# A change to a kernel

A Trainium2 kernel in raw Bass. Each change is traced through the code before it is run; then its result is given, and at the end why.

## The inputs

From the reference program:

~~~python
kernel_name = 'mk_perceiver_d2_seqx_r4_9baca3'
~~~

The reference program's inputs, by name, type and shape:

~~~text
x: float32 [1, 128, 256]
ctx_1024: float32 [1, 12544, 256]
mask_BxSxS2_bf1: bool [1, 128, 12544]
L0_xattn_Wq: float32 [256, 256]
L0_xattn_Wkv: float32 [256, 512]
L0_xattn_Wo: float32 [256, 256]
L0_attn_Wq: float32 [256, 768]
L0_attn_Wk: float32 [256, 768]
L0_attn_Wv: float32 [256, 1536]
L0_attn_Wg: float32 [256, 1536]
L0_attn_Wo: float32 [1536, 256]
L0_attn_conv_q: float32 [768, 4]
L0_attn_conv_k: float32 [768, 4]
L0_attn_conv_v: float32 [1536, 4]
L0_attn_Wgk: float32 [256, 12]
L0_attn_Wb: float32 [256, 12]
L0_attn_b_b: float32 [12]
L0_attn_A_log: float32 [12]
L0_attn_dt_bias: float32 [12]
L0_attn_g_norm_weight: float32 [128]
L0_ffn_router_w: float32 [8, 256]
L0_ffn_router_b: float32 [8]
L0_ffn_expert_w: float32 [8, 256, 256]
L0_ffn_expert_b: float32 [8, 256]
L1_xattn_Wq: float32 [256, 256]
L1_xattn_bq: float32 [256]
L1_xattn_Wk: float32 [256, 256]
L1_xattn_bk: float32 [256]
L1_xattn_Wv: float32 [256, 256]
L1_xattn_bv: float32 [256]
L1_attn_Wqkv: float32 [768, 256]
L1_attn_Wout: float32 [256, 256]
L1_attn_Wgate: float32 [256, 256]
L1_attn_bgate: float32 [256]
L1_attn_decay_param: float32 [16]
L1_ffn_Wg: float32 [256, 8]
L1_ffn_bg: float32 [8]
L1_ffn_We: float32 [8, 256, 256]
L1_ffn_be: float32 [8, 256]
~~~

## The kernel

This version passes the check below. Parts that the changes do not touch are left out, as marked.

~~~python
from contextlib import ExitStack
import concourse.bass as bass
from concourse import mybir
F32 = mybir.dt.float32
BF16 = mybir.dt.bfloat16
U8 = mybir.dt.uint8
ALU = mybir.AluOpType
ACT = mybir.ActivationFunctionType
AX = mybir.AxisListType
P = 128
D = 256
DC = D // P
M = 12544
CT = 7
CH = CT * P
HT = (4, 3)
HW = (HT[0] * P, HT[1] * P)
HO = (0, HW[0])
HCH = CH // 2
NCH = M // CH
# ... lines 21 to 32 stand in the diff
VW = H1 * (D1 + 1) + D1 - 1
NH, DK, DV = 12, 64, 128
KB = NH * DK // P
VB = NH * DV // P
CB = 2 * KB + VB
TAPS = 4
GH = 4
NG = NH // GH
LEVELS = (1, 2, 4, 8, 16, 32, 64)
E = 8
HL, DL = 16, 16
def build(nc, a, out):
    sems = {}
    counts = {}
    ctx = ExitStack()
    def S(name):
        if name not in sems:
            sems[name] = nc.alloc_semaphore(name)
        return sems[name]
    def renew(keep):
        old = [sems.pop(name) for name in list(sems) if name not in keep]
        counts.clear()
        nc.clear_and_free_semaphores(old)
        with nc.Block() as block:
            @block.gpsimd
            def _(pool):
                pool.nop()
    def some(value):
        return not (isinstance(value, int) and value <= 0)
    def nth(name):
        counts[name] = counts.get(name, 0) + 1
        return counts[name]
    def bc(ap, axis, shape):
        return ap.unsqueeze(axis).to_broadcast(shape)
    def wcols(w, c=DC):
        return w.rearrange("(c p) n -> p c n", c=c)
    def sb(st, name, shape, dt=F32):
        return st.enter_context(nc.sbuf_tensor(name, shape, dt))
    def running_maximum(dve, x, c, s, mx, top, run, reads, steps):
        dve.wait_ge(S("smread" + x), reads * (c + 1))
        dve.tensor_reduce(top[:], mx[:], AX.X, ALU.max).then_inc(S("maxstep" + x), 1)
        dve.wait_ge(S("maxstep" + x), steps * c + 1)
        dve.tensor_tensor(run[:, s], run[:, 1 - s], top[:], ALU.max).then_inc(S("maxstep" + x), 1)
        dve.wait_ge(S("maxstep" + x), steps * c + 2)
    with ctx:
        psum = ctx.enter_context(nc.psum_tensor("bank", [P, 8, 512], F32))
        bank = [psum[:, i, :] for i in range(8)]
        bankb = [b.bitcast(BF16) for b in bank]
        keep = ctx.enter_context(ExitStack())
        xres = sb(keep, "xres", [P, D])
        ident = sb(keep, "ident", [P, P])
        identb = sb(keep, "identb", [P, P], BF16)
        onesb = sb(keep, "onesb", [P, P], BF16)
        tri = sb(keep, "tri", [P, P])
        below = sb(keep, "below", [P, P])
        mhalf = sb(keep, "mhalf", [P, NH])
# ... lines 89 to 118 left out
        ew = sb(keep, "ew", [P, E * DC, D])
# ... lines 120 to 128 left out
        def load_later_weights(eng, part):
            def get(dst, src):
                eng.dma_start(dst, src).then_inc(S("gw_in"), 16)
            if part == 0:
                get(Wc[:, :, 0:KB * P], wcols(a["L0_attn_Wq"]))
                get(Wc[:, :, KB * P:2 * KB * P], wcols(a["L0_attn_Wk"]))
            elif part == 1:
                get(Wc[:, :, 2 * KB * P:], wcols(a["L0_attn_Wv"]))
            elif part == 2:
                get(Wg[:], wcols(a["L0_attn_Wg"]))
            elif part == 3:
                get(Wo[:], wcols(a["L0_attn_Wo"], NH))
            elif part == 4:
                get(Wgb[:, :, 0:NH], wcols(a["L0_attn_Wgk"]))
                get(Wgb[:, :, NH:], wcols(a["L0_attn_Wb"]))
            elif part == 5:
                get(convw[:, 0:KB], wcols(a["L0_attn_conv_q"], KB))
                get(convw[:, KB:2 * KB], wcols(a["L0_attn_conv_k"], KB))
                get(convw[:, 2 * KB:], wcols(a["L0_attn_conv_v"], VB))
            elif part == 6:
                get(gbias[:, 0:NH], a["L0_attn_dt_bias"].partition_broadcast(P))
                get(gbias[:, NH:], a["L0_attn_b_b"].partition_broadcast(P))
                get(nA[:], a["L0_attn_A_log"].partition_broadcast(P))
                get(gnw[:], a["L0_attn_g_norm_weight"].partition_broadcast(P))
            elif part == 7:
                eng.dma_start(ew[:], a["L0_ffn_expert_w"].rearrange("e (c p) d -> p (e c) d", p=P)
                              ).then_inc(S("ew0_in"), 16)
        GW_LOADS = 14
        WEIGHT_PARTS = 8
        xa = ExitStack()
        Wo0 = sb(xa, "Wo0", [P, DC, D])
        run0 = sb(xa, "run0", [P, 2, H0])
        acc0 = sb(xa, "acc0", [P, H0, D0 + 1])
        o0 = sb(xa, "o0", [P, D])
        oT0 = sb(xa, "oT0", [P, DC, P])
        rd0 = sb(xa, "rd0", [P, H0])
        fl0 = sb(xa, "fl0", [P, H0])
        l0 = ExitStack()
        Wq0 = sb(l0, "Wq0", [P, DC, D])
        Wk0 = sb(l0, "Wk0", [P, DC, D])
        WTk = sb(l0, "WTk", [P, DC, D])
        Wv01 = sb(l0, "Wv01", [P, DC, 2, D])
        q0 = sb(l0, "q0", [P, DC, P])
        ctx0 = sb(l0, "ctx0", [P, 2, CT, D])
        ctxT0 = sb(l0, "ctxT0", [P, DC, CH])
        kT0 = sb(l0, "kT0", [P, DC, CH])
        v0 = sb(l0, "v0", [P, 2, CT, H0, D0])
        mask0 = sb(l0, "mask0", [P, 2, CH], U8)
        pen0 = sb(l0, "pen0", [P, CH], BF16)
        gate0 = sb(l0, "gate0", [P, 2])
        sc0 = sb(l0, "sc0", [P, 2, H0, CH])
        mx0 = sb(l0, "mx0", [P, H0, 2])
        top0 = sb(l0, "top0", [P, H0])
        neg0 = sb(l0, "neg0", [P, H0])
        dm0 = sb(l0, "dm0", [P, 2, H0])
        f0 = sb(l0, "f0", [P, 2, H0])
        den0 = sb(l0, "den0", [P, 2, H0, 2])
        pT0 = sb(l0, "pT0", [P, 2, H0 * P])
        ots0 = sb(l0, "ots0", [P, H0 // 2 * P])
        v1s = sb(l0, "v1s", [P, 2, CT, VW])
# ... lines 189 to 195 stand in the diff
        def chunk_of(c):
            return ctx_rows[bass.ds(c * CH, CH), :].rearrange("(t p) d -> p t d", p=P)
        with nc.Block() as block:
            @block.sync
            def _(sp):
                sp.dma_start(xres[:], a["x"].rearrange("b q d -> (b q) d")).then_inc(S("x_in"), 16)
                sp.dma_start(Wq0[:], wcols(a["L0_xattn_Wq"])).then_inc(S("wq0_in"), 16)
                for c in range(2):
                    sp.dma_start(ctx0[:, c], chunk_of(c)).then_inc(S(f"ctx0_{c}"), 16)
                    if c == 0:
                        sp.dma_start(Wk0[:], wcols(a["L0_xattn_Wkv"][:, 0:D])).then_inc(S("wk0_in"), 16)
                    sp.dma_start(mask0[:, c], mask_rows[:, c * CH:(c + 1) * CH]).then_inc(S(f"mask0_{c}"), 16)
                    if c == 0:
                        for k, name in ((1, "L1_xattn_Wk"), (2, "L1_xattn_Wv"), (0, "L1_xattn_Wq")):
                            sp.dma_start(raw1[:, k], wcols(a[name])).then_inc(S("raw1_in"), 16)
                        sp.dma_start(Wv01[:, :, 0, :], wcols(a["L0_xattn_Wkv"][:, D:2 * D])).then_inc(S("wv0_in"), 16)
                        sp.dma_start(b1[:, 0, :], a["L1_xattn_bq"].rearrange("(c p) -> p c", c=DC),
                                     allow_slow_non_contiguous=True).then_inc(S("b1_in"), 16)
                        for b in range(DC):
                            sp.dma_start(b1[:, 1, b:b + 1],
                                         a["L1_xattn_bk"][b * P:(b + 1) * P].rearrange("(h d one) -> d h one", d=D1, one=1),
                                         allow_slow_non_contiguous=True).then_inc(S("b1_in"), 16)
                sp.dma_start(Wo0[:], wcols(a["L0_xattn_Wo"])).then_inc(S("wo0_in"), 16)
            @block.gpsimd
            def _(pool):
                pool.memset(eps6[:], 1e-6).then_inc(S("eps6"), 1)
                pool.memset(mhalf[:], -0.5).then_inc(S("mhalf"), 1)
                pool.wait_ge(S("mhalf"), 1)
                pool.memset(ident[:], 0.0).then_inc(S("ident"), 1)
                pool.wait_ge(S("ident"), nth("ident"))
                pool.affine_select(out=ident[:], in_=ident[:], compare_op=ALU.not_equal, fill=1.0, base=0,
                                              pattern=[[-1, P]], channel_multiplier=1).then_inc(S("ident"), 1)
                pool.wait_ge(S("ident"), nth("ident"))
                ln_pool(pool, "ln0")
                pool.memset(acc0[:], 0.0).then_inc(S("acc0"), 1)
                pool.memset(run0[:], LOWEST).then_inc(S("run0_lowest"), 1)
                v = v1s[:].rearrange("p s t w -> p (s t) w")
                pool.memset(v[:, :, 0:H1 * (D1 + 1)].rearrange("p t (h d) -> p t h d", h=H1)[:, :, :, D1],
                            1.0).then_inc(S("v1_ones"), 1)
                pool.memset(v[:, :, H1 * (D1 + 1):], 0.0).then_inc(S("v1_ones"), 1)
            @block.vector
            def _(dve):
                dve.wait_ge(S("x_in"), 16)
                ln_dve(dve, "ln0")
                dve.wait_ge(S("q0_psum"), 1)
                dve.tensor_scalar(q0[:].rearrange("p b q -> p (b q)"), bank[1][:, 0:D], S0, None,
                                  ALU.mult).then_inc(S("q0"), 1)
            @block.tensor
            def _(pe):
                pe.wait_ge(S("ident"), 2)
                ln_pe(pe, "ln0", 0)
                pe.wait_ge(S("ln0_hT"), 1)
                pe.wait_ge(S("wq0_in"), 16)
                for b in range(DC):
                    for k in range(DC):
                        ins = pe.matmul(bank[1][:, b * P:(b + 1) * P], Wq0[:, k, b * P:(b + 1) * P], hT[:, k, :],
                                        start=(k == 0), stop=(k == DC - 1))
                ins.then_inc(S("q0_psum"), 1)
            @block.scalar
            def _(act):
                ln_act(act, "ln0", 0)
        SX, KV, PT, OT, OB = (0, 3), (1, 2), (4, 5), 6, 7
        TG = ((0, 0, 4), (1, 0, 4), (0, 4, 3), (1, 4, 3))
        PLAN0 = ((("T0", "T1"), ("T2", "T3")), (("K0", "K1"), ("K2", "K3")), (("S0", "S1"), ("J0", "S2", "S3")),
                 (("S4", "S5", "V0"), ("J1", "S6", "S7", "M0")), (("V1", "E0", "E1", "E2", "E3"), ("V2", "V3")),
                 (("J2",), ("V4", "V5")), (("V6", "F0"), ("J3",)))
        ALL0 = tuple(op for before, after in PLAN0 for op in before + after)
        PRO0 = ALL0[0:8] + ("W0",) + ALL0[8:]
        KVO = tuple(op for op in ALL0 if op[0] in "KJV")
        NKV = len(KVO)
        def kv_bank(op, s):
            return KV[(s + KVO.index(op)) % 2]
        def kv_done(op, c):
            return NKV * c + KVO.index(op) + 1
        def steps(eng, step, last):
            step(0, 0, 0)
            with eng.Fori(0, (NCH - 2) // 2) as i:
                step(i * 2 + 1, 1, i)
                step(i * 2 + 2, 0, i + 1)
            last(NCH - 1, 1, (NCH - 2) // 2)
        with nc.Block() as block:
            @block.gpsimd
            def _(pool):
                pool.tensor_copy(identb[:], ident[:]).then_inc(S("identb"), 1)
                pool.wait_ge(S("identb"), nth("identb"))
                pool.memset(onesb[:], 1.0).then_inc(S("onesb"), 1)
                pool.wait_ge(S("onesb"), nth("onesb"))
                pool.memset(tri[:], 1.0).then_inc(S("tri"), 1)
                pool.wait_ge(S("tri"), nth("tri"))
                pool.affine_select(out=tri[:], in_=tri[:], compare_op=ALU.is_ge, fill=0.0, base=0,
                                              pattern=[[1, P]], channel_multiplier=-1).then_inc(S("tri"), 1)
                pool.wait_ge(S("tri"), nth("tri"))
                pool.memset(below[:], 1.0).then_inc(S("below"), 1)
                pool.wait_ge(S("below"), nth("below"))
                pool.affine_select(out=below[:], in_=below[:], compare_op=ALU.is_gt, fill=0.0, base=0,
                                              pattern=[[-1, P]], channel_multiplier=1).then_inc(S("below"), 1)
                pool.wait_ge(S("below"), nth("below"))
                def parts(c, k):
                    half, b = k // 2, k % 2
# ... lines 295 to 302 stand in the diff
                    pool.wait_ge(S("k21"), 4 * c + k + 1)
                    pool.tensor_tensor(f, f, kh[:, 0, b], ALU.subtract).then_inc(S("kr1"), 1)
                    pool.wait_ge(S("kr1"), 4 * c + k + 1)
                    pool.tensor_tensor(kh[:, 2, b], f, kh[:, 1, b], ALU.subtract).then_inc(S("k31"), 1)
                for c in range(NCH):
                    for k in range(4):
                        parts(c, k)
            @block.sync
            def _(sp):
                def load(c, s):
                    if some(4 * (c - 1)):
                        sp.wait_ge(S("xp0"), 4 * (c - 1))
                    sp.dma_start(ctx0[:, s], chunk_of(c)).then_inc(S(f"ctx0_{s}"), 16)
                    if some(c - 1):
                        sp.wait_ge(S("pen0"), c - 1)
# ... lines 318 to 325 stand in the diff
                                 v1s[:, c % 2].rearrange("p t w -> p (t w)")).then_inc(S(f"vscr_{c % 2}"), 16)
                for c in range(NCH):
                    store_keys(c, 0)
                    store_values(c)
                    store_keys(c, 1)
                    if c + 2 < NCH:
                        load(c + 2, c % 2)
# ... lines 333 to 339 stand in the diff
                def kv_free(op, c):
                    i = KVO.index(op)
                    if some(NKV * c + i - 1):
                        pe.wait_ge(S("kvread0"), NKV * c + i - 1)
                def side(op, c, s, n):
                    k = int(op[1:])
                    if op[0] == "T":
                        if k == 0:
                            pe.wait_ge(S(f"ctx0_{s}"), 16 * n + 16)
                            if some(8 * c):
                                pe.wait_ge(S("smread0"), 8 * c)
                        if k >= 2:
                            pe.wait_ge(S("ctxT0"), 4 * c + k - 1)
                        h, t0, nt = TG[k]
                        for t in range(nt):
                            ins = pe.transpose(bank[SX[k % 2]][:, t * P:(t + 1) * P], ctx0[:, s, t0 + t, h * P:(h + 1) * P],
                                               ident[:])
                        ins.then_inc(S("xp0"), 1)
                    elif op[0] == "K":
                        half, b = k // 2, k % 2
                        if isinstance(c, int) and c == 0:
                            pe.wait_ge(S("wk0_in"), 16)
                        pe.wait_ge(S("ctxT0"), 4 * c + 2 * half + 2)
                        kv_free(op, c)
                        for i in range(DC):
                            ins = pe.matmul(bank[kv_bank(op, s)][:, 0:HCH], Wk0[:, i, b * P:(b + 1) * P],
                                            ctxT0[:, i, half * HCH:(half + 1) * HCH], start=(i == 0), stop=(i == DC - 1))
                        ins.then_inc(S("kv0"), 1)
                    elif op[0] == "W":
                        pe.wait_ge(S("raw1_in"), 48)
                        for w_, b in ((1, OT), (2, OB), (0, PT[0])):
                            for i in range(DC):
                                for o in range(DC):
                                    ins = pe.transpose(bank[b][:, (i * DC + o) * P:(i * DC + o + 1) * P],
                                                       raw1[:, w_, o, i * P:(i + 1) * P], ident[:])
                            ins.then_inc(S("WT1_psum"), 1)
                    elif op[0] == "J":
                        half, b = k // 2, k % 2
                        if isinstance(c, int) and c == 0 and k == 0:
                            pe.wait_ge(S("WT1"), 3)
                        kv_free(op, c)
                        for i in range(DC):
                            ins = pe.matmul(bank[kv_bank(op, s)][:, 0:HW[half]], WTk[:, i, b * P:(b + 1) * P],
                                            ctxT0[:, i, HO[half]:HO[half] + HW[half]], start=(i == 0), stop=(i == DC - 1))
                        ins.then_inc(S("kv0"), 1)
                    elif op[0] == "S":
                        if isinstance(c, int) and c == 0:
                            pe.wait_ge(S("q0"), 1)
                        half, h = k // H0, k % H0
                        pe.wait_ge(S("kvread0"), kv_done(f"K{2 * half + h // 2}", c))
                        if k == 0:
                            pe.wait_ge(S("ctxT0"), 4 * c + 4)
                        if k >= 2:
                            pe.wait_ge(S("smread0"), 8 * c + k - 1)
                        r = slice(h % 2 * D0, (h % 2 + 1) * D0)
                        pe.matmul(bank[SX[k % 2]][:, 0:HCH], q0[r, h // 2, :],
                                  kT0[r, h // 2, half * HCH:(half + 1) * HCH],
                                  start=True, stop=True).then_inc(S("sm0"), 1)
                    elif op[0] == "V":
# ... lines 399 to 406 left out
                def turn_exps(c, s, t):
                    pe.wait_ge(S("exp0"), 8 * c + (4 if (t + 1) * P <= HCH else 8))
                    if some(CT * c + t - 1):
# ... lines 410 to 414 left out
                def values(c, s, t):
                    pe.wait_ge(S("pT0"), CT * c + t + 1)
                    if t == 0:
                        if some(c):
# ... lines 419 to 446 left out
                turn(NCH - 1)
            @block.vector
            def _(dve):
                def side(op, c, s, n):
                    k = int(op[1:])
                    if op[0] == "T":
                        h, t0, nt = TG[k]
                        dve.wait_ge(S("xp0"), 4 * c + k + 1)
                        if some(NKV * c):
# ... lines 456 to 458 left out
                    elif op[0] == "S":
                        half, h = k // H0, k % H0
                        dve.wait_ge(S("sm0"), 8 * c + k + 1)
                        if k == 0:
                            dve.wait_ge(S("pen0"), c + 1)
                            if some(CT * (c - 1)):
# ... lines 465 to 471 left out
                    elif op[0] == "M":
                        running_maximum(dve, "0", c, s, mx0, top0, run0, 8, 2)
                        if some(8 * c):
                            dve.wait_ge(S("exp0"), 8 * c)
                        dve.tensor_scalar(neg0[:], run0[:, s], -1.0, None, ALU.mult).then_inc(S("neg0"), 1)
                        if some(c - 1):
# ... lines 478 to 495 left out
                def penalty(c, s, n):
                    dve.wait_ge(S(f"mask0_{s}"), 16 * n + 16)
                    if some(8 * c):
# ... lines 499 to 520 left out
            def _(act):
                def side(op, c, s, n):
                    k = int(op[1:])
                    if op[0] == "K":
                        half, b = k // 2, k % 2
                        act.wait_ge(S("kv0"), kv_done(op, c))
                        if some(8 * c):
# ... lines 528 to 530 left out
                    elif op[0] == "W":
                        act.wait_ge(S("WT1_psum"), 1)
                        act.copy(WTk[:].rearrange("p k (b d h) -> p (k b) h d", b=DC, d=D1),
                                 bank[OT].rearrange("p (kb h d) -> p kb h d", kb=DC * DC, d=D1)).then_inc(S("WT1"), 1)
# ... lines 535 to 538 left out
                    elif op[0] == "J":
# ... lines 540 to 543 left out
                        if some(4 * c + k - 1):
                            act.wait_ge(S("k31"), 4 * c + k - 1)
                        act.activation(kf[:, k % 2, 0:HW[half]], bank[kv_bank(op, s)][:, 0:HW[half]], ACT.Identity,
                                       bias=b1[:, 1, b:b + 1]).then_inc(S("kvread0"), 1)
                    elif op[0] == "V":
                        act.wait_ge(S("kv0"), kv_done(op, c))
                        if some(CT * (c - 1)):
                            act.wait_ge(S("pv0"), CT * (c - 1))
                        if k == 0:
                            if isinstance(c, int) and c == 0:
                                act.wait_ge(S("v1_ones"), 2)
                            if some(16 * n):
                                act.wait_ge(S(f"vscr_{s}"), 16 * n)
                        act.copy(v0[:, s, k], bank[kv_bank(op, s)][:, 0:D].rearrange("p (h d) -> p h d", h=H0))
                        act.copy(v1s[:, s, k, 0:H1 * (D1 + 1)].rearrange("p (h d) -> p h d", h=H1)[:, :, 0:D1],
                                 bank[kv_bank(op, s)][:, D:2 * D].rearrange("p (h d) -> p h d", h=H1)
                                 ).then_inc(S("kvread0"), 1)
                    elif op[0] == "E":
                        exps(c, s, 0, k)
                    elif op[0] == "F":
# ... lines 564 to 570 left out
                def take_exps(c, s, t):
                    act.wait_ge(S("pt0"), CT * c + t + 1)
                    if some(CT * c + t - 1):
# ... lines 574 to 594 left out
        half = sb(gd, "half", [P, 2])
# ... lines 596 to 612 left out
        at = sb(gd, "at", [P, NH, P])
# ... lines 614 to 624 left out
        with nc.Block() as block:
            @block.gpsimd
            def _(pool):
# ... lines 628 to 631 left out
                for n, z in enumerate(LEVELS):
# ... lines 633 to 672 left out
                for n in range(1, len(LEVELS)):
                    pool.wait_ge(S("AT"), NG)
                    if some(NG * (n - 2)):
# ... lines 676 to 685 left out
            def _(dve):
# ... lines 687 to 760 left out
                    dve.tensor_tensor(at[:, hb(g)], b4(5 + g), DT[:, hb(g)], ALU.mult).then_inc(S("at"), 1)
# ... lines 762 to 790 left out
                    dve.tensor_tensor(oh[:, hb(g)], oh[:, hb(g)], bc(ss[:, hb(g)], 2, [P, GH, DV]), ALU.mult).then_inc(S("on"), 1)
# ... lines 792 to 795 left out
            def _(act):
# ... lines 797 to 814 left out
                for k, b in enumerate((6, 0, 1)):
# ... lines 816 to 820 left out
                for k, b in enumerate((5, 6, 0, 2, 3, 4)):
# ... lines 822 to 857 left out
            def _(pe):
# ... lines 859 to 887 left out
                for g, b in enumerate((6, 0, 1)):
# ... lines 889 to 897 left out
                for g, b in enumerate((5, 6, 0)):
                    pe.matmul(bank[b][:], tri[:], R[:, 1, hb(g)].rearrange("p h t -> p (h t)"), start=True,
                              stop=True).then_inc(S("dsum"), 1)
                for g, b in enumerate((2, 3, 4)):
# ... lines 902 to 911 left out
                for g in range(NG):
                    if some(g):
                        pe.wait_ge(S("rs"), g)
                    heads(g, g, lambda h: kz[:, h], kn, "KK")
                for g in range(NG):
                    pe.wait_ge(S("A"), g + 1)
                    if some(g - 1):
# ... lines 919 to 928 left out
                for n in range(1, len(LEVELS) - 1):
                    pe.wait_ge(S("Am"), n)
                    for g in range(NG):
                        pe.wait_ge(S("XU"), 2 * NG + 2 * (g + 1))
                        if some(NG * (n - 2) + g + 1):
                            pe.wait_ge(S("X"), NG * (n - 2) + g + 1)
                        if some(NG * (n - 2) + g + 1):
# ... lines 936 to 969 left out
        def experts(tag, router, router_rows, router_bias, expert_bias, top, last, loads=None, clears=None):
# ... lines 971 to 995 left out
            with nc.Block() as block:
                @block.sync
                def _(sp):
                    if router_rows:
                        sp.dma_start(rw[:], router).then_inc(S(n("rw_in")), 16)
                    else:
                        sp.dma_start(rwT[:], wcols(router)).then_inc(S(n("rw_in")), 16)
# ... lines 1003 to 1011 left out
                def _(pool):
# ... lines 1013 to 1018 left out
                def _(pe):
                    def expert(i):
                        if i >= 2:
                            pe.wait_ge(S(n("eT")), i - 1)
                        for k in range(DC):
                            for c in range(DC):
                                ins = pe.transpose(bank[3 + i % 2][:, (k * DC + c) * P:(k * DC + c + 1) * P],
                                                   ew[:, i * DC + c, k * P:(k + 1) * P], ident[:])
# ... lines 1027 to 1052 left out
                def _(act):
# ... lines 1054 to 1071 left out
                def _(dve):
# ... lines 1073 to 1088 left out
                            dve.wait_ge(S(n("step")), nth(n("step")))
                        dve.tensor_scalar(eq[:], lg[:], best[:, 0:1], None, ALU.is_ge).then_inc(S(n("step")), 1)
                        dve.wait_ge(S(n("step")), nth(n("step")))
                        dve.tensor_tensor(eq[:], eq[:], order[:], ALU.mult).then_inc(S(n("step")), 1)
                        dve.wait_ge(S(n("step")), nth(n("step")))
                        dve.tensor_reduce(best[:], eq[:], AX.X, ALU.max).then_inc(S(n("step")), 1)
                        dve.wait_ge(S(n("step")), nth(n("step")))
                        dve.tensor_scalar(pick[:], eq[:], best[:, 0:1], None, ALU.is_ge).then_inc(S(n("step")), 1)
                        dve.wait_ge(S(n("step")), nth(n("step")))
                        if r:
                            dve.tensor_tensor(chosen[:], chosen[:], pick[:], ALU.add).then_inc(S(n("step")), 1)
                            dve.wait_ge(S(n("step")), nth(n("step")))
                        else:
                            dve.tensor_copy(chosen[:], pick[:]).then_inc(S(n("step")), 1)
                            dve.wait_ge(S(n("step")), nth(n("step")))
                    dve.wait_ge(S(n("ex")), 1)
                    dve.tensor_tensor(wt[:], ex[:], chosen[:], ALU.mult).then_inc(S(n("step")), 1)
                    dve.wait_ge(S(n("step")), nth(n("step")))
                    dve.tensor_reduce(total[:], ex[:] if top == 1 else wt[:], AX.X, ALU.add).then_inc(S(n("step")), 1)
                    dve.wait_ge(S(n("step")), nth(n("step")))
                    dve.reciprocal(total[:], total[:]).then_inc(S(n("step")), 1)
                    dve.wait_ge(S(n("step")), nth(n("step")))
                    dve.tensor_scalar(wt[:], wt[:], total[:, 0:1], None, ALU.mult).then_inc(S(n("wt")), 1)
                    dve.wait_ge(S(n("wt")), nth(n("wt")))
                    for e in range(E):
                        dve.wait_ge(S(n("y")), e // 2 + 1)
                        dve.scalar_tensor_tensor(out=xres[:], in0=bank[(5, 6, 7, 0)[e // 2]][:, (e % 2) * D:(e % 2 + 1) * D],
                                                     scalar=wt[:, e:e + 1], in1=xres[:], op0=ALU.mult, op1=ALU.add).then_inc(S(n("step")), 1)
                        dve.wait_ge(S(n("step")), nth(n("step")))
                    dve.wait_ge(S(n("bias_psum")), 1)
                    dve.tensor_tensor(xres[:], xres[:], bank[2][:, 0:D], ALU.add).then_inc(S(n("x")), 1)
                    dve.wait_ge(S(n("x")), nth(n("x")))
            mo.close()
        lw = ExitStack()
        lraw = sb(lw, "lraw", [P, 10, D])
        xb = ExitStack()
        acc1 = sb(xb, "acc1", [P, H1, D1 + 1])
        bv1 = sb(xb, "bv1", [P, D])
        rd1 = sb(xb, "rd1", [P, H1])
        o1 = sb(xb, "o1", [P, D])
        l1 = ExitStack()
        R1, PR = 3, 6
        qrows = sb(l1, "qrows", [KONES, 2, H1, P], BF16)
        krows = [sb(l1, f"krows{half}", [KONES, R1, H1, HW[half]], BF16) for half in range(2)]
        v1 = sb(l1, "v1", [P, R1, CT, VW])
        mx1 = sb(l1, "mx1", [P, 2, H1])
        run1 = sb(l1, "run1", [P, 2, H1])
        dm1 = sb(l1, "dm1", [P, 2, H1])
        f1 = sb(l1, "f1", [P, 2, H1])
        HP = 32
        neg1 = sb(l1, "neg1", [P, H1])
        n31 = sb(l1, "n31", [P, 3, HP], BF16)
        n3T1 = sb(l1, "n3T1", [3 * HP, 2, P], BF16)
        p1 = sb(l1, "p1", [P, PR, GH * P])
        ots1 = sb(l1, "ots1", [P, GH * P])
        qscr = nc.dram_tensor("qscr", (3, D, P), BF16).ap()
# ... lines 1145 to 1166 stand in the diff
            sp.dma_start(bv1[:], a["L1_xattn_bv"].partition_broadcast(P)).then_inc(S("bv1_in"), 16)
        def l1_clears(pool):
# ... lines 1169 to 1174 stand in the diff
        SM1, ST1, OT1 = (0, 2), (4, 5, 6), 7
        UNITS = CT * H1 // GH
        PAIRS = UNITS // 2
        SPLIT = 8
        PLAN1 = (
            ("S8",), ("S9", "R"), ("S10", "S11"), ("S12",), ("S13",), ("S14",), ("S15",),
            ("S0",), ("M", "S1"), ("S2",), ("S3",), ("S4",), ("S5", "S6"), ("S7",))
        def plan1(c, p):
            for op in PLAN1[p]:
                if op == "R":
                    if c > 0:
                        yield "R", c - 1, 0
                elif op == "M":
                    if c + 1 < NCH:
                        yield "M", c + 1, 0
                else:
                    h = int(op[1:])
                    d = c + 1 + (h < SPLIT)
                    if d < NCH:
                        yield "S", d, h
        PRO1 = tuple(("S", 0, h) for h in range(H1)) + (("S", 1, 0), ("M", 0, 0)) + tuple(("S", 1, h) for h in range(1, SPLIT))
        SMSEQ = PRO1 + tuple(op for c in range(NCH) for p in range(PAIRS) for op in plan1(c, p)) + (("R", NCH - 1, 0),)
        SMPOS = {op: i for i, op in enumerate(SMSEQ)}
        def sm_bank(op):
            return SM1[SMPOS[op] % 2]
        def krow(h):
            return h % (P // D1) * DC + h // (P // D1)
        with nc.Block() as block:
            @block.sync
            def _(sp):
                def rows(c):
                    sp.wait_ge(S("n3T1"), c + 1)
# ... lines 1207 to 1212 stand in the diff
                sp.wait_ge(S("qscr"), 16)
                for j in range(NJ):
                    sp.dma_start(qrows[j * D1:(j + 1) * D1, 0],
# ... lines 1216 to 1226 stand in the diff
                        gather(sp, c + 2, 1)
                        sp.wait_ge(S("pv1"), UNITS * c)
                        fetch_values(sp, c + 2)
                    if c + 1 < NCH:
                        rows(c + 1)
# ... lines 1232 to 1237 stand in the diff
            @block.tensor
            def _(pe):
                def sm_free(op):
                    i = SMPOS[op] - 2
                    if i >= 0:
                        kind, c, h = SMSEQ[i]
                        if kind == "S":
                            pe.wait_ge(S("smread1"), H1 * c + h + 1)
                        elif kind == "M":
                            pe.wait_ge(S("n3T1"), c + 1)
                        else:
                            pe.wait_ge(S("acc1"), 2 * c + 3)
                def score(c, h):
# ... lines 1251 to 1257 stand in the diff
                                        krows[half][0:KROWS, r, krow(h), :], start=True, stop=True)
                    ins.then_inc(S("sm1"), 1)
                def turn_maximum(c):
                    pe.wait_ge(S("n31"), c + 1)
                    sm_free(("M", c, 0))
                    pe.transpose(bankb[sm_bank(("M", c, 0))][0:3 * HP, 0:P], n31[:].rearrange("p k h -> p (k h)"),
                                 identb[:]).then_inc(S("mt1"), 1)
                def turn(c):
                    pe.wait_ge(S("ots1"), c + 1)
                    sm_free(("R", c, 0))
                    b = sm_bank(("R", c, 0))
                    for j in range(4):
                        ins = pe.transpose(bank[b][:, j * P:(j + 1) * P], ots1[:, j * P:(j + 1) * P], ident[:])
                    ins.then_inc(S("ob1"), 1)
                def side(kind, c, h):
                    if kind == "S":
                        score(c, h)
                    elif kind == "M":
                        turn_maximum(c)
                    else:
                        turn(c)
# ... lines 1279 to 1286 stand in the diff
                    if some(g - 2):
                        pe.wait_ge(S("exp1"), g - 2)
                    half = t // HT[0]
                    cols = slice((t - half * HT[0]) * P, (t - half * HT[0] + 1) * P)
                    for i in range(GH):
                        h = GH * j + i
                        ins = pe.matmul(bank[ST1[g % 3]][:, i * P:(i + 1) * P], krows[half][:, c % R1, krow(h), cols],
                                        qrows[:, c % 2, h, :], start=True, stop=True)
                    ins.then_inc(S("st1"), 1)
                def values(c, u):
                    t, j, g = u // 4, u % 4, UNITS * c + u
                    pe.wait_ge(S("exp1"), g + 1)
                    if u == 0:
                        if some(c):
                            pe.wait_ge(S("ots1"), c)
                        pe.wait_ge(S(f"v1_{c % R1}"), 16 * (c // R1 + 1))
                    for i in range(GH):
                        h = GH * j + i
                        ins = pe.matmul(bank[OT1][32 * i:32 * i + 32, j * P:(j + 1) * P],
                                        v1[:, c % R1, t, h * (D1 + 1):h * (D1 + 1) + 32],
                                        p1[:, g % PR, i * P:(i + 1) * P],
                                        start=(u == 0), stop=(t == CT - 1), skip_group_check=True)
                    ins.then_inc(S("pv1"), 1)
                ln_pe(pe, "ln2", 4)
                pe.wait_ge(S("ln2_hT"), 1)
                for b in range(DC):
                    for i in range(DC):
                        ins = pe.matmul(bank[5][:, b * P:(b + 1) * P], WTq[:, i, b * P:(b + 1) * P],
                                        hT[:, i, :], start=(i == 0), stop=(i == DC - 1))
                ins.then_inc(S("q1_psum"), 1)
                pe.wait_ge(S("qrows_in"), 16 * NJ)
                for op in PRO1:
                    side(*op)
                scores(0, 0)
                scores(0, 1)
                for c in range(NCH):
                    for p in range(PAIRS):
                        if p + 1 < PAIRS:
                            scores(c, 2 * p + 2)
                            scores(c, 2 * p + 3)
                        elif c + 1 < NCH:
                            scores(c + 1, 0)
                            scores(c + 1, 1)
                        for op in plan1(c, p):
                            side(*op)
                        values(c, 2 * p)
                        values(c, 2 * p + 1)
                turn(NCH - 1)
            @block.vector
            def _(dve):
                def query():
                    dve.wait_ge(S("q1_psum"), 1)
                    for b in range(DC):
                        dve.tensor_scalar(qf[:, b], bank[5][:, b * P:(b + 1) * P], b1[:, 0, b:b + 1], S1,
                                                    ALU.add, ALU.mult).then_inc(S("qf"), 1)
                        dve.wait_ge(S("qf"), nth("qf"))
                    dve.tensor_copy(q3[:, 0], qf[:]).then_inc(S("q3"), 1)
# ... lines 1344 to 1350 left out
                def largest(c, h):
                    b = sm_bank(("S", c, h))
                    dve.wait_ge(S("sm1"), H1 * c + h + 1)
# ... lines 1354 to 1356 left out
                def maximum(c):
                    s = c % 2
                    dve.wait_ge(S("smread1"), H1 * (c + 1))
# ... lines 1360 to 1362 left out
                    if some(c):
                        dve.wait_ge(S("mt1"), c)
                    dve.tensor_scalar(n31[:, 0, 0:H1], run1[:, s], -1.0, None, ALU.mult).then_inc(S("maxstep1"), 1)
                    if some(c - 1):
# ... lines 1367 to 1369 left out
                    dve.tensor_tensor(neg1[:], neg1[:], n31[:, 0, 0:H1], ALU.subtract).then_inc(S("maxstep1"), 1)
                    dve.wait_ge(S("maxstep1"), 5 * c + 4)
                    dve.tensor_copy(n31[:, 1, 0:H1], neg1[:]).then_inc(S("maxstep1"), 1)
                    dve.wait_ge(S("maxstep1"), 5 * c + 5)
                    dve.tensor_tensor(n31[:, 2, 0:H1], neg1[:], n31[:, 1, 0:H1], ALU.subtract).then_inc(S("n31"), 1)
                def read_out(c):
                    dve.wait_ge(S("pv1"), UNITS * (c + 1))
                    if some(c):
                        dve.wait_ge(S("ob1"), c)
                    dve.tensor_copy(ots1[:], bank[OT1][:]).then_inc(S("ots1"), 1)
                def rescale(c):
                    dve.wait_ge(S("acc1"), 2 * c + 1)
                    dve.wait_ge(S("f1"), c + 1)
                    dve.tensor_tensor(acc1[:], acc1[:], bc(f1[:, c % 2, :], 2, [P, H1, D1 + 1]), ALU.mult).then_inc(S("acc1"), 1)
                    dve.wait_ge(S("acc1"), 2 * c + 2)
                    dve.wait_ge(S("ob1"), c + 1)
                    dve.tensor_tensor(acc1[:], acc1[:],
                                      bank[sm_bank(("R", c, 0))].rearrange("p (h d) -> p h d", h=H1)[:, :, 0:D1 + 1],
                                      ALU.add).then_inc(S("acc1"), 1)
                def side(kind, c, h):
                    if kind == "S":
                        largest(c, h)
                        if h == H1 - 1:
                            maximum(c)
                    elif kind == "R":
# ... lines 1395 to 1399 left out
                for c in range(NCH):
                    if some(c):
# ... lines 1402 to 1405 left out
                read_out(NCH - 1)
                rescale(NCH - 1)
            @block.scalar
            def _(act):
# ... lines 1410 to 1414 left out
                def softmax(c, u):
                    g = UNITS * c + u
                    act.wait_ge(S("st1"), g + 1)
                    if some(g - PR + 1):
# ... lines 1419 to 1424 left out
                for c in range(NCH):
                    for p in range(PAIRS):
# ... lines 1427 to 1429 left out
                        elif c + 1 < NCH:
# ... lines 1431 to 1449 left out
        with nc.Block() as block:
            @block.sync
            def _(sp):
                dp = a["L1_attn_decay_param"].rearrange("(c h) -> c h", c=DC)
                for c in range(DC):
                    sp.dma_start(dec[:, c:c + 1], dp[c].unsqueeze(1).to_broadcast([HL // DC, DL]).unsqueeze(2)
# ... lines 1456 to 1459 left out
            def _(pool):
# ... lines 1461 to 1471 left out
            def _(dve):
                dve.reciprocal(rd1[:], acc1[:, :, D1]).then_inc(S("lstep"), 1)
                dve.wait_ge(S("lstep"), nth("lstep"))
                o3 = o1[:].rearrange("p (h d) -> p h d", h=H1)
                dve.tensor_tensor(o3, acc1[:, :, 0:D1], bc(rd1[:], 2, [P, H1, D1]), ALU.mult).then_inc(S("lstep"), 1)
# ... lines 1477 to 1504 left out
                for c in range(DC):
                    d = dec[:, c:c + 1].to_broadcast([P, P])
# ... lines 1507 to 1510 left out
                for c in range(DC):
                    d = dec[:, c:c + 1].to_broadcast([P, P])
# ... lines 1513 to 1538 left out
            def _(act):
# ... lines 1540 to 1558 left out
            def _(pe):
                pe.wait_ge(S("lraw_in"), 48)
                for i in range(5):
                    if i >= 2:
                        if some(i - 1):
                            pe.wait_ge(S("lT"), i - 1)
                    for k in range(DC):
                        for c in range(2):
                            ins = pe.transpose(bank[1 + i % 2][:, (k * 2 + c) * P:(k * 2 + c + 1) * P],
                                               lraw[:, 2 * i + c, k * P:(k + 1) * P], ident[:])
# ... lines 1569 to 1598 left out
def kernel(**inputs):
# ... lines 1600 to 1605 left out
    for name, value in inputs.items():
# ... lines 1607 to 1610 left out
        args[name] = nc.dram_tensor(name, v.shape, _mybir.dt.from_np(v.dtype), kind="ExternalInput").ap()
    result = nc.dram_tensor("out_0_dram", (1, P, D), F32, kind="ExternalOutput").ap()
# ... lines 1613 to 1615 left out
~~~

## The check

Each version is built for the chip and then run in the instruction-level simulator with its race detector on. The run must end, and the outputs must be finite and agree with the reference within bounds. A version can fail by a data race, a semaphore race, a deadlock, NaN or inf, wrong values, a read of memory that it has not written, or a refusal by the build. The simulator fills memory that was never written with NaN and refuses most reads of bytes that still belong to an earlier tile. The race detector takes semaphore waits and drains, with what follows from them, as order. Queue order serves between TensorE's matmuls and transposes, except in the row-tile case below; on another engine it does not order a compute instruction's write after an earlier compute instruction's read, whatever the distance. It also counts as data races, when nothing orders them, two engines on one PSUM bank and 32-partition quadrant, reads included; two matmuls from different row tiles of one tiling mode into one bank and quadrant; and two Pool instructions in which different Q7 cores both read or both write the same 16 partitions, the cores being counted from each operand's start partition. A wait on an engine's compute instruction covers its earlier compute instructions. Most reads of SBUF or PSUM bytes last written under another tensor's name are refused, padding included.

## Change 1, to the kernel above

~~~diff
--- before.py
+++ after.py
@@ -21,12 +21,14 @@
 LN_EPS = 1e-5
 MASKED = float(2.0 ** 100)
 LOWEST = -float(2.0 ** 101)
+TWO_ONES = 1.0 + 127.0 / 65536.0
 H0, D0 = 4, 64
 S0 = D0 ** -0.5
 H1, D1 = 16, 16
 S1 = D1 ** -0.5
-K_TERM = (0, 1, 0, 1, 2, 0)
-Q_TERM = (0, 0, 1, 1, 0, 2)
+K_TERM = (0, 1, 2, 0, 1, 0)
+Q_TERM = (0, 0, 0, 1, 1, 2)
+K_RUNS = ((0, 3), (3, 2), (5, 1))
 NJ = len(K_TERM)
 KROWS = NJ * D1
 KONES = KROWS + 3
@@ -189,7 +191,7 @@
         kf = sb(l0, "kf", [P, 2, HW[0]])
         kt3 = [sb(l0, f"kt3{half}", [P, 3, DC, HW[half]], BF16) for half in range(2)]
         raw1 = v0[:, 1].rearrange("p t h d -> p (t h d)")[:, 0:3 * DC * D].rearrange("p (w c d) -> p w c d", w=3, c=DC)
-        kscr = [nc.dram_tensor(f"kscr{half}", (NCH, 3, P, DC, HW[half]), BF16).ap() for half in range(2)]
+        kscr = [nc.dram_tensor(f"kscr{half}", (NCH, NJ, P, DC, HW[half]), BF16).ap() for half in range(2)]
         vscr = nc.dram_tensor("vscr", (NCH, P, CT, VW), F32).ap()
         ctx_rows = a["ctx_1024"].rearrange("b m d -> (b m) d")
         mask_rows = a["mask_BxSxS2_bf1"].rearrange("b q m -> (b q) m")
@@ -295,8 +297,8 @@
                     kh, f = kt3[half], kf[:, k % 2, 0:HW[half]]
                     pool.wait_ge(S("kvread0"), kv_done(f"J{k}", c))
                     if b == 0:
-                        if some(16 * c):
-                            pool.wait_ge(S(f"kscr{half}"), 16 * c)
+                        if some(48 * c):
+                            pool.wait_ge(S(f"kscr{half}"), 48 * c)
                     pool.tensor_copy(kh[:, 0, b], f).then_inc(S("k11"), 1)
                     pool.wait_ge(S("k11"), 4 * c + k + 1)
                     pool.tensor_tensor(kh[:, 1, b], f, kh[:, 0, b], ALU.subtract).then_inc(S("k21"), 1)
@@ -318,8 +320,9 @@
                     sp.dma_start(mask0[:, s], mask_rows[:, bass.ds(c * CH, CH)]).then_inc(S(f"mask0_{s}"), 16)
                 def store_keys(c, half):
                     sp.wait_ge(S("k31"), 4 * c + 2 * half + 2)
-                    sp.dma_start(kscr[half][c].rearrange("k p b m -> p k (b m)"),
-                                 kt3[half][:].rearrange("p k b m -> p k (b m)")).then_inc(S(f"kscr{half}"), 16)
+                    for j, n in K_RUNS:
+                        sp.dma_start(kscr[half][c, j:j + n].rearrange("k p b m -> p k (b m)"),
+                                     kt3[half][:, 0:n].rearrange("p k b m -> p k (b m)")).then_inc(S(f"kscr{half}"), 16)
                 def store_values(c):
                     sp.wait_ge(S("kvread0"), kv_done("V6", c))
                     sp.dma_start(vscr[c].rearrange("p t w -> p (t w)"),
@@ -333,7 +336,7 @@
                     if c < WEIGHT_PARTS:
                         load_later_weights(sp, c)
                 for half in range(2):
-                    sp.wait_ge(S(f"kscr{half}"), 16 * NCH)
+                    sp.wait_ge(S(f"kscr{half}"), 48 * NCH)
                     sp.wait_ge(S(f"vscr_{half}"), 16 * NCH // 2)
             @block.tensor
             def _(pe):
@@ -1145,22 +1148,14 @@
         q3 = sb(l1, "q3", [P, 3, DC, P], BF16)
         qf = sb(l1, "qf", [P, DC, P])
         def gather(sp, c, half):
-            for j in range(NJ):
-                sp.dma_start(krows[half][j * D1:(j + 1) * D1, c % R1].rearrange("d h m -> d (h m)"),
-                             kscr[half][c, K_TERM[j]].rearrange("(d h) b m -> d (h b m)", d=D1)
-                             ).then_inc(S(f"krows{half}_{c % R1}"), 16)
+            sp.dma_start(krows[half][0:KROWS, c % R1].rearrange("r h m -> r (h m)"),
+                         kscr[half][c].rearrange("j (d h) b m -> (j d) (h b m)", d=D1)
+                         ).then_inc(S(f"krows{half}_{c % R1}"), 16)
         def fetch_values(sp, c):
             sp.dma_start(v1[:, c % R1].rearrange("p t w -> p (t w)"),
                          vscr[c].rearrange("p t w -> p (t w)")).then_inc(S(f"v1_{c % R1}"), 16)
         def l1_loads(sp):
-            gather(sp, 0, 0)
-            gather(sp, 0, 1)
-            for half in range(2):
-                sp.dma_start(krows[half][KROWS:KONES].rearrange("p s h (r c) -> p (s h r) c", c=P),
-                             onesb[KROWS:KONES].unsqueeze(1).to_broadcast([3, R1 * H1 * HT[half], P])
-                             ).then_inc(S("krows_ones"), 16)
-            fetch_values(sp, 0)
-            for c in range(1, R1):
+            for c in range(2):
                 gather(sp, c, 0)
                 gather(sp, c, 1)
                 fetch_values(sp, c)
@@ -1169,6 +1164,13 @@
             pool.memset(n31[:], 0.0).then_inc(S("n31_zero"), 1)
             pool.memset(acc1[:], 0.0).then_inc(S("acc1"), 1)
             pool.memset(run1[:], LOWEST).then_inc(S("run1_lowest"), 1)
+            pool.wait_ge(S("n31_zero"), 1)
+            pool.wait_ge(S("acc1"), 1)
+            pool.wait_ge(S("run1_lowest"), 1)
+            for half in range(2):
+                pool.memset(krows[half][KROWS:KONES].rearrange("p s h m -> p (s h m)").bitcast(F32),
+                            TWO_ONES).then_inc(S("krows_ones"), 1)
+                pool.wait_ge(S("krows_ones"), half + 1)
         renew(("ew0_in",))
         experts("moe0", a["L0_ffn_router_w"], True, a["L0_ffn_router_b"], a["L0_ffn_expert_b"], 1, False,
                 l1_loads, l1_clears)
@@ -1207,6 +1209,13 @@
                     for k in range(3):
                         sp.dma_start(qrows[KROWS + k:KROWS + k + 1, c % 2],
                                      n3T1[k * HP:k * HP + H1, c % 2, :]).then_inc(S(f"mrow1_{c % 2}"), 16)
+                def late_weights(sp, part):
+                    if part == 0:
+                        o = (0, 6, 8, 10)
+                        for k, name in enumerate(("L1_attn_Wqkv", "L1_attn_Wout", "L1_attn_Wgate")):
+                            sp.dma_start(lraw[:, o[k]:o[k + 1]], wcols(a[name], o[k + 1] - o[k])).then_inc(S("lraw_in"), 16)
+                    elif part == 1:
+                        sp.dma_start(ew[:], a["L1_ffn_We"].rearrange("e (c p) d -> p (e c) d", p=P)).then_inc(S("moe1ew_in"), 16)
                 sp.wait_ge(S("q3"), 3)
                 sp.dma_start(qscr.rearrange("k (b p) q -> p (k b) q", b=DC),
                              q3[:].rearrange("p k b q -> p (k b) q")).then_inc(S("qscr"), 16)
@@ -1216,11 +1225,10 @@
                                  qscr[Q_TERM[j]].rearrange("(h d) q -> d h q", d=D1)).then_inc(S("qrows_in"), 16)
                 sp.wait_ge(S("qrows_in"), 16 * NJ)
                 sp.dma_start(qrows[0:KROWS, 1], qrows[0:KROWS, 0]).then_inc(S("qrows_copy"), 16)
+                gather(sp, 2, 0)
+                gather(sp, 2, 1)
                 rows(0)
-                sp.dma_start(ew[:], a["L1_ffn_We"].rearrange("e (c p) d -> p (e c) d", p=P)).then_inc(S("moe1ew_in"), 16)
-                for k, name in enumerate(("L1_attn_Wqkv", "L1_attn_Wout", "L1_attn_Wgate")):
-                    o = (0, 6, 8, 10)
-                    sp.dma_start(lraw[:, o[k]:o[k + 1]], wcols(a[name], o[k + 1] - o[k])).then_inc(S("lraw_in"), 16)
+                fetch_values(sp, 2)
                 for c in range(NCH):
                     if R1 <= c + 2 < NCH:
                         sp.wait_ge(S("st1"), UNITS * c)
@@ -1232,6 +1240,8 @@
                     if c + 3 < NCH:
                         sp.wait_ge(S("st1"), UNITS * c + HT[0] * 4)
                         gather(sp, c + 3, 0)
+                    else:
+                        late_weights(sp, c + 3 - NCH)
             @block.gpsimd
             def _(pool):
                 ln_pool(pool, "ln2")
@@ -1251,7 +1261,7 @@
                     r, b = c % R1, sm_bank(("S", c, h))
                     if h == 0:
                         for half in range(2):
-                            pe.wait_ge(S(f"krows{half}_{r}"), 16 * NJ * (c // R1 + 1))
+                            pe.wait_ge(S(f"krows{half}_{r}"), 16 * (c // R1 + 1))
                     sm_free(("S", c, h))
                     for half in range(2):
                         ins = pe.matmul(bank[b + half][:, 0:HW[half]], qrows[0:KROWS, 0, h, :],
@@ -1279,8 +1289,6 @@
                 def scores(c, u):
                     t, j, g = u // 4, u % 4, UNITS * c + u
                     if u == 0:
-                        if c == 0:
-                            pe.wait_ge(S("krows_ones"), 32)
                         if c == 1:
                             pe.wait_ge(S("qrows_copy"), 16)
                         pe.wait_ge(S(f"mrow1_{c % 2}"), 48 * (c // 2 + 1))
~~~

### Trace

1. The hunks in order.
 - Constants: adds `TWO_ONES`, reorders `K_TERM` and `Q_TERM`, adds `K_RUNS`.
 - `kscr` second dim goes from 3 to NJ = 6.
 - Pool `parts`: wait on `kscr{half}` goes from 16c to 48c.
 - `store_keys`: three DMAs per half, sixteen each on `kscr{half}`.
 - End of that block: `kscr{half}` wait becomes 48*NCH.
 - `gather`: one DMA of 96 rows in place of six. `l1_loads`: the ones DMA goes, and chunk 2 is no longer loaded there.
 - `l1_clears`: three waits, two Pool memsets of `krows` rows 96 to 98, each waited.
 - L1 sync: `late_weights` defined; `gather(2, *)` before `rows(0)`, `fetch_values(2)` after; the `ew` and `lraw` loads move to the end of the chunk loop.
 - PE: `krows` wait is 16 per round; the `krows_ones` wait is removed.

2. The constant. Two bf16 ones side by side are 0x3F803F80. The exponent field gives 1.0, and the mantissa is 0x003F80 = 16256. 16256 / 2^23 = 127/65536, so the fp32 value is exactly `1.0 + 127.0 / 65536.0`, with no rounding. Both halves of every word become bf16 1.0.

3. The term pairs. Old (K,Q): 00, 10, 01, 11, 20, 02. New: 00, 10, 20, 01, 11, 02. The sets are equal; only the row order inside the contraction moves. The query side writes `qrows[j * D1:...]` from `Q_TERM[j]`. The key side must put `K_TERM[j]` in row block j. `K_RUNS` writes j 0..2 from `kt3[:, 0:3]` (terms 0, 1, 2), j 3..4 from `0:2` (0, 1), and j 5 from `0:1` (0). That is (0,1,2,0,1,0), equal to `K_TERM`. All six blocks of each chunk are written, with no gap and no overlap.

4. Is the one-DMA gather addressable? Source `kscr[half][c]` is (6, 128, 2, HW), read as "j (d h) b m -> (j d) (h b m)" with d = 16, h = 8. The stride of d is 8*2*HW = 16HW, and 16 of those make 256HW, the stride of j, so (j d) folds into one dim of 96. The inner run is 16HW contiguous elements: 8192 for half 0, 6144 for half 1. The destination is `krows[half][0:96, slot]`, 96 rows of H1*HW = 16HW elements. Row j*16+d gets term `K_TERM[j]`, partition d*8.., as the six old DMAs gave. The SBUF side takes its partitions from dim 0 only, as the Trainium skill's SBUF page demands. The shapes match.

5. The `kscr` counts. Can Pool overwrite `kt3[half]` while a store still reads it? At c = 0, `some(0)` skips the wait. At c = 1 the wait is 48, all three stores of chunk 0 for that half; at c = 7 it is 336; at c = 13 it is 624. The stores of chunk c for that half need `k31` at 4c+2half+2, which comes only after Pool passed its wait, so no later DMA can fill the count. The final wait 48*14 = 672 equals 14 chunks times 3 DMAs times 16. All DRAM writes have landed before the L1 gathers. The DMA page's caution about a partly filled shared count does not bite, since each wait is for the whole total.

6. The Pool memsets. `krows[half][96:99]` viewed "p (s h m)" has 24576 bf16 for half 0 and 18432 for half 1; as fp32, 12288 and 9216, both whole. The partition start is 96, SBUF only, and Pool may write it. The core rule counts cores from each operand's start, so a memset at start 96 can put core 0 on partitions that core 6 wrote in `n31`, `acc1` or `run1`. The added waits on `n31_zero`, `acc1` and `run1_lowest` at 1 stand before it, and a wait on the last covers earlier Pool work. After each memset `pool.wait_ge(S("krows_ones"), half + 1)` orders it before the next one and before anything later on Pool.

7. The removed PE wait. Who orders rows 96 to 98 before `scores(0, 0)`? The memsets run in the `experts` block and the matmul in the following `nc.Block()`. Pool has itself waited for completion before that block closes. The printed code relies on the same join elsewhere with different data: `identb` is written and waited by Pool alone in the second block, and `turn_maximum` reads it on PE with no PE wait, after its semaphore was renewed. So completion plus the block end is the ordering. No other printed line waits on `krows_ones`. The scoring matmul in `score` reads only `0:KROWS`, so it needs no ones.

8. Disjointness. The gathers write rows 0 to 95 and the memsets 96 to 98, so they may overlap in time in the same block. The old DMA read of `onesb` is gone; nothing depends on it there.

9. Chunk slots with R1 = 3. `l1_loads` fills chunks 0 and 1. Chunk 2 goes to slot 2, first used there, so it needs no wait for release. In the loop `R1 <= c + 2` starts at c = 1 with chunk 3 half 1, while chunk 3 half 0 goes at c = 0 after `st1 >= 16`. Chunks 0, 1, 2, 3.. are each gathered once per half. PE waits: chunk 2, 16 on `krows{half}_2`; chunk 3, 32 on slot 0; chunk 13, slot 1, c//3+1 = 5, 80, from chunks 1, 4, 7, 10, 13. Values likewise: `fetch_values` for 2 once, then c+2 from 3.

10. Could the new order deadlock? `rows(0)` waits for `n3T1 >= 1`, which needs `M` of chunk 0. PE reaches it in `PRO1` after S of chunk 0 and (S,1,0), needing only chunks 0 and 1, loaded in the earlier block. The first S of chunk 2 is in `plan1(0, 7)`, after `gather(2, *)` was issued before `rows(0)`. `values(2, 0)` waits `v1_2` at 16; that fetch follows `rows(0)` with nothing between. No cycle.

11. Reuse behind slot 2: `gather(5, 0)` at c = 2 waits `st1 >= 56+16`, past all half 0 reads of chunk 2, including its `score` reads, which PE issued earlier in order. Its increments cannot serve the earlier wait for 16.

12. Late weights. c+3 < 14 holds to c = 10. c = 11 gives part 0: three `lraw` loads of 6, 2 and 2 blocks, 48 on `lraw_in`, which the later PE wait demands. c = 12 gives part 1: `ew`, 16 on `moe1ew_in`. c = 13 gives part 2, nothing. Each runs once. `lraw` and `ew` keep their own allocations; the printed readers come in later blocks. Lines 1431 to 1449, which close this block, are left out; nothing printed there conflicts.

13. Weighing. Values, counts, slots and shapes all agree. The riskiest new access is the PE read of the Pool-written ones rows with no wait of its own; `pool.wait_ge(S("krows_ones"), half + 1)` followed by the end of the block closes it. The forecast is that the version passes.

Verdict before the run: it passes the check (chance of passing: 90 in 100).

### Result

The version passed the check. It also gave the right result on a Trainium2 chip.

## Why change 1 passed

A near version failed with a data race:

~~~text
RaceCondition: Serialization hazard (Pool instruction with Q7 core 6 writing SBUF partitions 96-111 then Pool instruction with Q7 core 0 writing SBUF partitions 96-111): the earlier instruction is Pool instruction #309 and engine Pool is only synchronized with Pool instructions through #306 when the current instruction issues; two Q7 cores both reading, or both writing, the same 16 SBUF partitions at the same time can corrupt data and hang the Pool engine (seen on trn2 hardware). Make the Pool engine wait for the earlier instruction's completion before it issues the current one.
Earlier instruction:
[cut]
~~~

From that version to this one:

~~~diff
--- before.py
+++ after.py
@@ -1165,7 +1165,11 @@
             pool.memset(acc1[:], 0.0).then_inc(S("acc1"), 1)
             pool.memset(run1[:], LOWEST).then_inc(S("run1_lowest"), 1)
+            pool.wait_ge(S("n31_zero"), 1)
+            pool.wait_ge(S("acc1"), 1)
+            pool.wait_ge(S("run1_lowest"), 1)
             for half in range(2):
                 pool.memset(krows[half][KROWS:KONES].rearrange("p s h m -> p (s h m)").bitcast(F32),
                             TWO_ONES).then_inc(S("krows_ones"), 1)
+                pool.wait_ge(S("krows_ones"), half + 1)
         renew(("ew0_in",))
         experts("moe0", a["L0_ffn_router_w"], True, a["L0_ffn_router_b"], a["L0_ffn_expert_b"], 1, False,
~~~

The easiest place to break is the new Pool `memset` of `krows[half][KROWS:KONES]`. `KROWS` is 96, so the operand starts at partition 96, and by the settled rule, confirmed by the message, Q7 core 0 writes partitions 96-98 there. The memsets of `acc1` and `run1` just before start at partition 0 and cover 128 partitions, so core 6 writes 96-111 in each. The bytes differ, but two cores would write the same 16 partitions.

Program order on Pool does not prevent this. The Trainium skill's GPSIMD page says consecutive Pool instructions are no barrier between cores, and asks for a wait on the producer's completion semaphore before an instruction that reads what another core wrote; the message asks for the same wait between these two writes. The lines that close it are `pool.wait_ge(S("n31_zero"), 1)`, `pool.wait_ge(S("acc1"), 1)` and `pool.wait_ge(S("run1_lowest"), 1)`, all before the first `krows` memset.

The near version lacks exactly these and the wait after each `krows` memset. Its message reports core 6 then core 0 on partitions 96-111, with #309 the earlier instruction and Pool synchronized only through #306. That earlier instruction is likely the `run1` memset; the printed part does not name it.

`pool.wait_ge(S("krows_ones"), half + 1)` also orders each `krows` memset before any later Pool work. Removing that wait alone was not run.

The trace in hindsight. The forecast was right. Step 6 decided it: it placed core 0 of the start-96 memset on partitions that core 6 had written and named the three waits before it, which is what the near version's message shows. Step 13 ranked the PE read of the ones rows as riskiest, while the near version failed at the Pool writes of step 6. Steps 7 and 12 touched left-out lines; step 7 took the block end as the ordering for PE. The pass, in the simulator and on the chip, settles that doubt for this program, along with the slot and count questions of steps 5, 9 and 11.

To carry over. When a Pool instruction whose operand starts at a nonzero partition is added beside ones that start at 0, count the Q7 cores from each start, and check for a completion wait or an explicit drain between any two in which different cores both read or both write the same 16 partitions, even if their bytes are disjoint.
